# A change to a kernel

A Trainium2 kernel in Tile for eight cores. Each change is traced through the code before it is run; then its result is given, and at the end why.

## The inputs

From the reference program:

~~~python
kernel_name = 'mk_seq_postln_d2_jaxref_r4_5e042b'
~~~

The reference program's inputs, by name, type and shape, before any split over the cores:

~~~text
L0_attn_x: bfloat16 [8, 512, 256]
L0_attn_Wq: bfloat16 [256, 256]
L0_attn_bq: bfloat16 [256]
L0_attn_Wk: bfloat16 [256, 256]
L0_attn_bk: bfloat16 [256]
L0_attn_Wv: bfloat16 [256, 256]
L0_attn_bv: bfloat16 [256]
L0_attn_Wo: bfloat16 [256, 256]
L0_attn_bo: bfloat16 [256]
L0_attn_gamma: bfloat16 [256]
L0_attn_beta: bfloat16 [256]
L0_ffn_weight: bfloat16 [256, 256]
L1_attn_Wq: bfloat16 [256, 256]
L1_attn_Wkv: bfloat16 [128, 256]
L1_attn_Wproj: bfloat16 [256, 256]
L1_ffn_q_w: bfloat16 [1024, 256]
L1_ffn_k_w: bfloat16 [1024, 256]
L1_ffn_v_w: bfloat16 [64, 256, 128]
L1_ffn_o_w: bfloat16 [64, 128, 256]
L1_ffn_sel_v_w: bfloat16 [64, 256]
L1_ffn_sel_o_w: bfloat16 [64, 256]
L1_ffn_route_scale: bfloat16 [1]
~~~

## The kernel

This version passes the check below. Lines that stand in the diff are not repeated here, as marked.

~~~python
import heapq
import math
from contextlib import ExitStack as _Stack
import ml_dtypes
import numpy as np
from concourse import mybir
BF = mybir.dt.bfloat16
F32 = mybir.dt.float32
ALU = mybir.AluOpType
ACT = mybir.ActivationFunctionType
AX = mybir.AxisListType
NT = 4
CORES = ("core_a", "core_b", "hbm")
def input_shard_spec():
    return {"L0_attn_x": (CORES, None, None)}
def _const_tables():
    ident = np.eye(128, dtype=np.float32)
    p = np.arange(128)
    even = ((p // 16) % 2 == 0).astype(np.float32)
    masks = np.stack([even, 1.0 - even], axis=1)
    theta = 1.0 / 10000.0 ** (np.arange(0, 16, 2, dtype=np.float32) / 16)
    fr = np.arange(512, dtype=np.float32)[:, None] * theta[None, :]
    cos = np.concatenate([np.cos(fr), np.cos(fr)], axis=1)
# ... lines 24 to 34 stand in the diff
        tc.sbuf_pool(name="persist", bufs=1) as pp,
        tc.sbuf_pool(name="work", bufs=2) as wp,
        tc.tile_pool(name="dscr", bufs=1, space=_dram()) as dp,
        _Stack() as ltk,
        _Stack() as stk,
        tc.tile_pool(name="psc", bufs=3, space=_psum()) as psc,
        tc.tile_pool(name="pmm", bufs=3, space=_psum()) as pmm,
        tc.tile_pool(name="poa", bufs=2, space=_psum()) as poa,
    ):
        ep = stk.enter_context(tc.tile_pool(name="early", bufs=1))
        def mm():
            return pmm.tile([128, 512], F32, tag="mm", name="mm")
        def mmb():
            return pmm.tile([128, 1024], BF, tag="mm", name="mmb")
# ... lines 49 to 55 stand in the diff
        cs = consts[:, 130:].rearrange("p (n k) -> p n k", n=NT)
        def wload(name, eng, pool=None):
            w = ins[name]
            t = (pool or ep).tile([128, w.shape[0] // 128, w.shape[1]], BF, name=name + "_sb")
# ... lines 60 to 66 stand in the diff
            Y.dma_start(out=bq[:], in_=ins["L0_attn_bq"].rearrange("(k p o) -> p k o", p=128, o=1))
            bk = ep.tile([128, 2, 1], BF, name="bk")
# ... lines 69 to 85 stand in the diff
        Y.dma_start(out=sel_n[64:128, :], in_=ins["L1_ffn_sel_o_w"][:, :])
        qw_n = wload("L1_ffn_q_w", Y)
        kw_n = wload("L1_ffn_k_w", Y)
        vw = pp.tile([128, 64, 2, 128], BF, name="vw")
# ... lines 90 to 96 stand in the diff
        G.memset(ones[:], 1.0)
        ones_b = pp.tile([128, 128], BF, name="ones_b")
        G.memset(ones_b[:], 1.0)
        def tpose(dst_slices, src_slices, evac):
            n = len(src_slices)
            ps = mmb()
            for j, s in enumerate(src_slices):
                T.transpose(ps[:, 128 * j:128 * j + 128], s, ident)
            evac(dst_slices, ps[:, 0:128 * n])
        def vcopy(o, i):
            V.tensor_copy(o, i)
        def scopy(o, i):
            S.copy(o, i)
        rden_all = pp.tile([128, NT, 40], F32, name="rden_all")
        xT = ep.tile([128, 2, 512], BF, name="xT")
        for c in range(2):
            tpose(xT[:, c, :], [x_sb[:, n, 128 * c:128 * c + 128] for n in range(NT)], vcopy)
        xb = ep.tile([128, NT, 256], F32, name="xb")
        q0T = ep.tile([128, 2, 512], BF, name="q0T")
        k0T = ep.tile([128, 2, 2, 512], BF, name="k0T")
        v0 = ep.tile([128, NT, 16, 17], BF, name="v0")
        G.memset(v0[:, :, :, 16:17], 1.0)
        for c in range(2):
            ps = mm()
            for k in range(2):
                T.matmul(ps[:], lhsT=wq0[:, k, 128 * c:128 * c + 128], rhs=xT[:, k, :], start=k == 0, stop=k == 1)
            S.activation(q0T[:, c, :], ps[:], ACT.Identity, bias=bq[:, c, :])
            ps = mm()
            for k in range(2):
                T.matmul(ps[:], lhsT=wk0[:, k, 128 * c:128 * c + 128], rhs=xT[:, k, :], start=k == 0, stop=k == 1)
            V.tensor_scalar(out=k0T[:, c, 0, :], in0=ps[:], scalar1=bk[:, c, :], scalar2=mask_e, op0=ALU.add, op1=ALU.mult)
            V.tensor_scalar(out=k0T[:, c, 1, :], in0=ps[:], scalar1=bk[:, c, :], scalar2=mask_o, op0=ALU.add, op1=ALU.mult)
        def g_v0():
            for n in range(NT):
                ps = mm()
                for k in range(2):
# ... lines 133 to 143 stand in the diff
        selT = ep.tile([128, 2, 128], BF, name="selT")
        qwT = ep.tile([128, 2, 1024], BF, name="qwT")
        kwT = ep.tile([128, 2, 1024], BF, name="kwT")
        tsc = pp.tile([128, 3], F32, name="tsc")
        def g_tern():
# ... lines 149 to 187 stand in the diff
            mv = wp.tile([128, 2], F32, tag="mv", bufs=4, name="mv")
            V.bn_aggr(mv[:], st[:])
            rstd = wp.tile([128, 1], F32, tag="rstd", bufs=4, name="rstd")
            S.activation(rstd[:], mv[:, 1:2], ACT.Ln, bias=eps_t[:])
            S.activation(rstd[:], rstd[:], ACT.Exp, scale=-0.5)
            return mv, rstd
        def ln_apply(dst, src, mv, rstd):
            V.tensor_scalar(out=dst, in0=src, scalar1=mv[:, 0:1], scalar2=rstd[:], op0=ALU.subtract, op1=ALU.mult)
        def ln_apply_act(dst, src, mv, rstd):
            nb = wp.tile([128, 1], F32, tag="nb", bufs=4, name="nb")
            V.tensor_scalar(out=nb[:], in0=mv[:, 0:1], scalar1=rstd[:], scalar2=-1.0, op0=ALU.mult, op1=ALU.mult)
            S.activation(dst, src, ACT.Identity, scale=rstd[:], bias=nb[:])
        def tr_tok(src, tag):
            t = wp.tile([128, 2, 128], BF, tag=tag, name=tag)
            tpose(t[:].rearrange("p c n -> p (c n)"), [src[:, 0:128], src[:, 128:256]], vcopy)
            return t
        k1T = ep.tile([128, NT, 128], BF, name="k1T")
        v1 = ep.tile([128, NT, 4, 17], BF, name="v1")
        G.memset(v1[:, :, :, 16:17], 1.0)
        qpad = [ep.tile([128, 4, 4, 32], BF, name=f"qpad{i}") for i in range(2)]
        kpad = [ep.tile([128, 4, 32], BF, name=f"kpad{i}") for i in range(2)]
        for i in range(2):
            G.memset(qpad[i][:], 0.0)
            G.memset(kpad[i][:], 0.0)
        x3 = pp.tile([128, NT, 256], F32, name="x3")
        x3T = pp.tile([128, 2, 512], BF, name="x3T")
        qfT = pp.tile([128, 8, 512], BF, name="qfT")
        kfT = pp.tile([128, 8, 512], BF, name="kfT")
# ... lines 216 to 222 stand in the diff
            for c in range(2):
                for par in range(2):
                    p0 = ep.tile([128, 4, 4, 128], BF, tag="p0", bufs=5, name="p0")
                    p0s[c, par] = p0
                    for rg in range(4):
                        sc = psc.tile([128, 512], F32, tag="sc", name="sc")
                        for j in range(nk):
                            T.matmul(sc[:, 128 * j:128 * j + 128],
                                     lhsT=k0T[32 * rg:32 * rg + 32, c, par, 128 * j:128 * j + 128],
                                     rhs=q0T[32 * rg:32 * rg + 32, c, 128 * i:128 * i + 128],
# ... lines 233 to 243 stand in the diff
                    for rg in range(4):
                        h = c * 8 + rg * 2 + par
# ... lines 246 to 299 stand in the diff
            S.copy(v1[:, i, :, 0:16], ps[:, 320:384].rearrange("p (h d) -> p h d", d=16))
# ... lines 301 to 312 stand in the diff
            rb = wp.tile([128, 20, 16], BF, tag="rb", name="rb")
# ... lines 314 to 335 stand in the diff
            for g in range(4):
                p1 = ep.tile([128, 2, 4, 128], BF, tag="p1", bufs=6, name="p1")
                p1s.append(p1)
                for jj, j in enumerate(js):
                    sc = psc.tile([128, 512], F32, tag="sc", name="sc")
                    T.matmul(sc[:], lhsT=k1T[32 * g:32 * g + 32, j, :],
                             rhs=qT[32 * g:32 * g + 32, :, :], start=True, stop=True)
                    S.activation(p1[:, jj].rearrange("p r t -> p (r t)"), sc[:], ACT.Exp, scale=0.25)
                    if j == i:
                        pat, base, cm = [[0, 4], [1, 128]], 0, -1
                    else:
# ... lines 347 to 354 stand in the diff
                    h = g * 4 + r
# ... lines 356 to 396 stand in the diff
            S.activation(pe[:].rearrange("p g e -> p (g e)"), ps[:, 0:128], ACT.Exp, scale=-1.0)
            m1 = wp.tile([128, 16], F32, tag="m1", name="m1")
            V.tensor_reduce(out=m1[:], in_=lg[:], axis=AX.X, op=ALU.max)
            eq = wp.tile([128, 16, 8], F32, tag="eq", name="eq")
            V.tensor_tensor(out=eq[:], in0=lg[:], in1=m1[:].unsqueeze(2).to_broadcast([128, 16, 8]), op=ALU.is_ge)
            l2 = wp.tile([128, 16, 8], F32, tag="l2", name="l2")
            V.scalar_tensor_tensor(out=l2[:], in0=eq[:], scalar=-3e38, in1=lg[:], op0=ALU.mult, op1=ALU.add)
# ... lines 404 to 410 stand in the diff
            sm = wp.tile([128, 16], F32, tag="sm", name="sm")
            V.tensor_reduce(out=sm[:], in_=eq[:], axis=AX.X, op=ALU.add)
            V.tensor_scalar(out=sm[:], in0=sm[:], scalar1=1e-9, scalar2=None, op0=ALU.max)
            V.reciprocal(sm[:], sm[:])
# ... lines 415 to 427 stand in the diff
                    for h in range(4):
                        for k in range(2):
# ... lines 430 to 485 stand in the diff
                    for j in range(2):
# ... lines 487 to 541 stand in the diff
def _dram():
    from concourse import bass
    return bass.MemoryType.DRAM
~~~

## The check

Each version is built for the chip and then run in the instruction-level simulator with its race detector on. The run must end, and the outputs must be finite and agree with the reference within bounds. A version can fail by a data race, a semaphore race, a deadlock, NaN or inf, wrong values, a read of memory that it has not written, or a refusal by the build. The simulator fills memory that was never written with NaN and refuses most reads of bytes that still belong to an earlier tile. Tile gives a tile its slot at its first write; tiles of one tag take their slots in the order in which the code first writes them, while other ready work may be reordered; a deadlock over slots is found when the kernel is built.

## Change 1, to the kernel above

~~~diff
--- before.py
+++ after.py
@@ -24,11 +24,43 @@
     sin = np.concatenate([-np.sin(fr), np.sin(fr)], axis=1)
     cs = np.concatenate([cos, sin], axis=1).reshape(NT, 128, 32).transpose(1, 0, 2).reshape(128, NT * 32)
     return np.concatenate([ident, masks, cs], axis=1).astype(ml_dtypes.bfloat16)
+class _Plan:
+    def __init__(self):
+        self.free = {}
+        self.begin(0.0)
+    def begin(self, t):
+        self.cur, self.end, self.last, self.top = t, {}, None, t
+    def op(self, eng, dur):
+        t = self.cur + (0.12 if self.last not in (None, eng) else 0.0)
+        t = max(t, self.free.get(eng, 0.0)) + dur
+        self.free[eng] = self.end[eng] = self.cur = t
+        self.last = eng
+        self.top = max(self.top, t)
+class _Eng:
+    RATE = {"V": 0.85, "S": 0.84, "G": 0.85, "T": 0.52}
+    BASE = {"V": 0.07, "S": 0.08, "G": 0.15, "T": 0.0}
+    def __init__(self, plan, eng, name):
+        self._p, self._e, self._n = plan, eng, name
+    def __getattr__(self, m):
+        f = getattr(self._e, m)
+        def call(*a, **k):
+            o = k.get("out", a[0] if a else None)
+            n = math.prod(o.shape[1:])
+            d = self.BASE[self._n] + n * self.RATE[self._n] / 1000
+            if m == "reciprocal":
+                d *= 8
+            if m == "partition_broadcast":
+                d = 0.9
+            self._p.op(self._n, max(d, 0.03))
+            return f(*a, **k)
+        return call
 def kernel(tc, ins, outs):
     nc = tc.nc
+    plan = _Plan()
     out = outs[0]
     ins = {k: v[tuple(slice(None) for _ in v.shape)] for k, v in ins.items()}
-    V, S, G, T, Y = nc.vector, nc.scalar, nc.gpsimd, nc.tensor, nc.sync
+    V, S, G, T = (_Eng(plan, e, n) for e, n in ((nc.vector, "V"), (nc.scalar, "S"), (nc.gpsimd, "G"), (nc.tensor, "T")))
+    Y, SQ, GQ = nc.sync, nc.scalar, nc.gpsimd
     consts_np = _const_tables()
     consts_d = nc.inline_tensor(consts_np, name="ktab")
     with (
@@ -49,7 +81,7 @@
         x_sb = ep.tile([128, NT, 256], BF, name="x_sb")
         Y.dma_start(out=x_sb[:], in_=ins["L0_attn_x"][0].rearrange("(n p) d -> p n d", p=128))
         consts = pp.tile([128, consts_np.shape[1]], BF, name="consts")
-        S.dma_start(out=consts[:], in_=consts_d[:, :])
+        SQ.dma_start(out=consts[:], in_=consts_d[:, :])
         ident = consts[:, 0:128]
         mask_e = consts[:, 128:129]
         mask_o = consts[:, 129:130]
@@ -60,7 +92,7 @@
             eng.dma_start(out=t[:], in_=w.rearrange("(k p) n -> p k n", p=128))
             return t
         wq0 = wload("L0_attn_Wq", Y)
-        wk0 = wload("L0_attn_Wk", S)
+        wk0 = wload("L0_attn_Wk", SQ)
         wv0 = wload("L0_attn_Wv", Y)
         with nc.allow_non_contiguous_dma(reason="small bias columns"):
             bq = ep.tile([128, 2, 1], BF, name="bq")
@@ -69,17 +101,17 @@
             Y.dma_start(out=bk[:], in_=ins["L0_attn_bk"].rearrange("(k p o) -> p k o", p=128, o=1))
         rows = ep.tile([128, 4, 256], BF, name="rows")
         G.memset(rows[:, 1, :], 0.0)
-        G.dma_start(out=rows[0:1, 1, :], in_=ins["L0_attn_bo"].unsqueeze(0))
+        GQ.dma_start(out=rows[0:1, 1, :], in_=ins["L0_attn_bo"].unsqueeze(0))
         bo_row = rows[:, 1, :]
         for j, nm in ((0, "L0_attn_bv"), (2, "L0_attn_gamma"), (3, "L0_attn_beta")):
-            G.dma_start(out=rows[:, j, :], in_=ins[nm].unsqueeze(0).to_broadcast([128, 256]))
+            GQ.dma_start(out=rows[:, j, :], in_=ins[nm].unsqueeze(0).to_broadcast([128, 256]))
         bv_b, _, gam_b, bet_b = (rows[:, j, :] for j in range(4))
         rs_b = pp.tile([128, 1], BF, name="rs_b")
-        G.dma_start(out=rs_b[:], in_=ins["L1_ffn_route_scale"].unsqueeze(0).to_broadcast([128, 1]))
+        GQ.dma_start(out=rs_b[:], in_=ins["L1_ffn_route_scale"].unsqueeze(0).to_broadcast([128, 1]))
         wo0 = wload("L0_attn_Wo", Y)
-        wt_n = wload("L0_ffn_weight", S)
+        wt_n = wload("L0_ffn_weight", SQ)
         wq1_n = wload("L1_attn_Wq", Y)
-        wkv1_n = wload("L1_attn_Wkv", S)
+        wkv1_n = wload("L1_attn_Wkv", SQ)
         wp1_n = wload("L1_attn_Wproj", Y)
         sel_n = ep.tile([128, 256], BF, name="sel_n")
         Y.dma_start(out=sel_n[0:64, :], in_=ins["L1_ffn_sel_v_w"][:, :])
@@ -90,7 +122,7 @@
         vsrc = ins["L1_ffn_v_w"].rearrange("e (k p) n -> p e k n", p=128)
         for h in range(8):
             Y.dma_start(out=vw[:, 8 * h:8 * h + 8], in_=vsrc[:, 8 * h:8 * h + 8])
-        S.preload_act_table_set("natural_log_exp_and_others")
+        SQ.preload_act_table_set("natural_log_exp_and_others")
         eps_t = pp.tile([128, 1], F32, name="eps_t")
         G.memset(eps_t[:], 1e-5)
         ones = pp.tile([128, 128], F32, name="ones")
@@ -133,11 +165,11 @@
                     T.matmul(ps[:, 0:256], lhsT=xT[:, k, 128 * n:128 * n + 128], rhs=wv0[:, k, :], start=k == 0, stop=k == 1)
                 V.tensor_tensor(out=v0[:, n, :, 0:16], in0=ps[:, 0:256].rearrange("p (h d) -> p h d", h=16),
                                 in1=bv_b.rearrange("p (h d) -> p h d", h=16), op=ALU.add)
-                yield 1.0
+                yield 0.2
         def g_xb():
             for n in range(NT):
                 G.tensor_tensor(out=xb[:, n], in0=x_sb[:, n], in1=bet_b, op=ALU.add)
-                yield 3.0
+                yield 0.2
         ternT = ep.tile([128, 2, 256], BF, name="ternT")
         wqkv1T = ep.tile([128, 2, 384], BF, name="wqkv1T")
         wp1T = ep.tile([128, 2, 256], BF, name="wp1T")
@@ -149,39 +181,39 @@
             wabs = ep.tile([128, 512], BF, tag="wabs", name="wabs")
             asum = ep.tile([128, 1], F32, name="asum")
             S.activation(wabs[:], wt_n[:].rearrange("p k n -> p (k n)"), ACT.Abs, accum_out=asum[:])
-            yield 1.0
+            yield 0.2
             ps = mm()
             T.matmul(ps[:, 0:1], lhsT=ones[:], rhs=asum[:], start=True, stop=True)
             V.tensor_scalar(out=tsc[:, 0:1], in0=ps[:, 0:1], scalar1=1.0 / 65536.0, scalar2=1e-5, op0=ALU.mult, op1=ALU.max)
             V.tensor_scalar(out=tsc[:, 1:2], in0=tsc[:, 0:1], scalar1=0.5, scalar2=None, op0=ALU.mult)
             V.tensor_scalar(out=tsc[:, 2:3], in0=tsc[:, 0:1], scalar1=-0.5, scalar2=None, op0=ALU.mult)
-            yield 1.0
+            yield 0.2
             tern = ep.tile([128, 2, 256], BF, name="tern")
             tneg = ep.tile([128, 2, 256], BF, tag="tneg", name="tneg")
             V.tensor_scalar(out=tneg[:], in0=wt_n[:], scalar1=tsc[:, 2:3], scalar2=None, op0=ALU.is_lt)
             V.tensor_scalar(out=tern[:], in0=wt_n[:], scalar1=tsc[:, 1:2], scalar2=None, op0=ALU.is_gt)
             V.tensor_tensor(out=tern[:], in0=tern[:], in1=tneg[:], op=ALU.subtract)
-            yield 2.0
+            yield 0.2
             for c in range(2):
                 tpose(ternT[:, c, :], [tern[:, r, 128 * c:128 * c + 128] for r in range(2)], vcopy)
-                yield 1.0
+                yield 0.2
         def g_w1():
             for c in range(2):
                 tpose(wqkv1T[:, c, :], [wq1_n[:, 0, 128 * c:128 * c + 128], wq1_n[:, 1, 128 * c:128 * c + 128],
                                         wkv1_n[:, 0, 128 * c:128 * c + 128]], scopy)
-                yield 1.0
+                yield 0.2
             for c in range(2):
                 tpose(wp1T[:, c, :], [wp1_n[:, r, 128 * c:128 * c + 128] for r in range(2)], scopy)
-                yield 1.0
+                yield 0.2
             tpose(selT[:].rearrange("p c n -> p (c n)"), [sel_n[:, 0:128], sel_n[:, 128:256]], scopy)
-            yield 1.0
+            yield 0.2
         def g_wqk():
             for dst, src in ((kwT, kw_n), (qwT, qw_n)):
                 for c in range(2):
                     for r0 in (0, 4):
                         tpose(dst[:, c, 128 * r0:128 * r0 + 512],
                               [src[:, r, 128 * c:128 * c + 128] for r in range(r0, r0 + 4)], scopy)
-                        yield 1.0
+                        yield 0.2
         def ln_stats(src):
             st = wp.tile([128, 6], F32, tag="st", bufs=4, name="st")
             V.bn_stats(st[:], src)
@@ -216,7 +248,7 @@
         vf = pp.tile([128, NT, 8, 129], BF, name="vf")
         G.memset(vf[:, :, :, 128:129], 1.0)
         gT = pp.tile([128, 512], BF, name="gT")
-        god = dp.tile([2, 64, 256], BF, name="god")
+        god = dp.tile([NT, 128, 128], BF, name="god")
         def g_main(i):
             nk = i + 1
             p0s = {}
@@ -233,11 +265,11 @@
                                      start=True, stop=True)
                         S.activation(p0[:, rg, 0:nk, :], sc[:, 0:128 * nk].rearrange("p (j t) -> p j t", t=128),
                                      ACT.Exp, scale=0.25)
-                        yield 0.06 + 0.107 * nk
+                        yield "T"
                     G.affine_select(out=p0[:, :, i, :], in_=p0[:, :, i, :],
                                     pattern=[[0, 4], [1, 128]], compare_op=ALU.is_ge, fill=0.0,
                                     base=0, channel_multiplier=-1)
-            yield 0.8
+            yield 0.2
             av = mm()
             for c in range(2):
                 for par in range(2):
@@ -246,54 +278,54 @@
                         for j in range(nk):
                             T.matmul(av[:, 17 * h:17 * h + 17], lhsT=p0s[c, par][:, rg, j, :], rhs=v0[:, j, h, :],
                                      start=j == 0, stop=j == nk - 1)
-            yield 0.5 + 0.4 * nk
+            yield 0.2
             avv = av[:, 0:272].rearrange("p (h d) -> p h d", d=17)
             rd = rden_all[:, i, 0:16]
             V.reciprocal(rd.unsqueeze(2), avv[:, :, 16:17])
             o = wp.tile([128, 16, 16], BF, tag="o0", name="o0")
             V.tensor_tensor(out=o[:], in0=avv[:, :, 0:16], in1=rd.unsqueeze(2).to_broadcast([128, 16, 16]), op=ALU.mult)
-            yield 1.0
+            yield 0.2
             oT = tr_tok(o[:].rearrange("p h d -> p (h d)"), "o0T")
-            yield 0.8
+            yield 0.2
             ps = mm()
             for k in range(2):
                 T.matmul(ps[:, 0:256], lhsT=oT[:, k, :], rhs=wo0[:, k, :], start=k == 0, stop=False)
             T.matmul(ps[:, 0:256], lhsT=ones_b[:], rhs=bo_row, start=False, stop=True)
-            yield 0.7
+            yield 0.2
             mv, rstd = ln_stats(ps[:, 0:256])
             y = wp.tile([128, 256], F32, tag="y0", name="y0")
             V.scalar_tensor_tensor(out=y[:], in0=ps[:, 0:256], scalar=mv[:, 0:1], in1=gam_b, op0=ALU.subtract, op1=ALU.mult)
-            yield 1.2
+            yield 0.2
             pre = wp.tile([128, 256], F32, tag="pre", name="pre")
             V.scalar_tensor_tensor(out=pre[:], in0=y[:], scalar=rstd[:], in1=xb[:, i, :], op0=ALU.mult, op1=ALU.add)
             mv, rstd = ln_stats(pre[:])
-            yield 1.6
+            yield 0.2
             x1 = wp.tile([128, 256], BF, tag="x1", name="x1")
             ln_apply(x1[:], pre[:], mv, rstd)
             x1r = wp.tile([128, 256], F32, tag="x1r", name="x1r")
             ln_apply_act(x1r[:], pre[:], mv, rstd)
-            yield 0.5
+            yield 0.2
             x1T = tr_tok(x1[:], "x1T")
-            yield 0.8
+            yield 0.2
             ps = mm()
             for k in range(2):
                 T.matmul(ps[:, 0:256], lhsT=x1T[:, k, :], rhs=ternT[:, k, :], start=k == 0, stop=k == 1)
-            yield 0.6
+            yield 0.2
             pre = wp.tile([128, 256], F32, tag="pre", name="pre")
             V.scalar_tensor_tensor(out=pre[:], in0=ps[:, 0:256], scalar=tsc[:, 0:1], in1=x1r[:], op0=ALU.mult, op1=ALU.add)
             mv, rstd = ln_stats(pre[:])
-            yield 1.6
+            yield 0.2
             x2 = wp.tile([128, 256], BF, tag="x2", name="x2")
             ln_apply(x2[:], pre[:], mv, rstd)
             x2r = wp.tile([128, 256], F32, tag="x2r", name="x2r")
             ln_apply_act(x2r[:], pre[:], mv, rstd)
-            yield 0.5
+            yield 0.2
             x2T = tr_tok(x2[:], "x2T")
-            yield 0.8
+            yield 0.2
             ps = mm()
             for k in range(2):
                 T.matmul(ps[:, 0:384], lhsT=x2T[:, k, :], rhs=wqkv1T[:, k, :], start=k == 0, stop=k == 1)
-            yield 0.6
+            yield 0.2
             qk = ps[:, 0:320].rearrange("p (h d) -> p h d", d=16)
             sq = wp.tile([128, 20, 16], F32, tag="sq", name="sq")
             S.activation(sq[:], qk, ACT.Square)
@@ -301,12 +333,12 @@
             ss = wp.tile([128, 20], F32, tag="ss", name="ss")
             V.tensor_reduce(out=ss[:], in_=sq[:], axis=AX.X, op=ALU.add)
             V.tensor_scalar(out=ss[:], in0=ss[:], scalar1=2.0 ** -60, scalar2=None, op0=ALU.max)
-            yield 1.0
+            yield 0.2
             S.activation(ss[:], ss[:], ACT.Ln)
             S.activation(ss[:], ss[:], ACT.Exp, scale=0.5)
             V.tensor_scalar(out=ss[:], in0=ss[:], scalar1=1e-6, scalar2=None, op0=ALU.add)
             V.reciprocal(ss[:], ss[:])
-            yield 1.1
+            yield 0.2
             qn = wp.tile([128, 20, 16], BF, tag="qn", name="qn")
             V.tensor_tensor(out=qn[:], in0=qk, in1=ss[:].unsqueeze(2).to_broadcast([128, 20, 16]), op=ALU.mult)
             ra = wp.tile([128, 20, 16], BF, tag="ra", name="ra")
@@ -314,22 +346,22 @@
             V.tensor_tensor(out=ra[:], in0=qn[:], in1=cs[:, i, 0:16].unsqueeze(1).to_broadcast([128, 20, 16]), op=ALU.mult)
             V.tensor_tensor(out=rb[:, :, 0:8], in0=qn[:, :, 8:16], in1=cs[:, i, 16:24].unsqueeze(1).to_broadcast([128, 20, 8]), op=ALU.mult)
             V.tensor_tensor(out=rb[:, :, 8:16], in0=qn[:, :, 0:8], in1=cs[:, i, 24:32].unsqueeze(1).to_broadcast([128, 20, 8]), op=ALU.mult)
-            yield 1.2
+            yield 0.2
             qp, kp = qpad[i % 2], kpad[i % 2]
             V.tensor_tensor(out=qp[:, :, :, 0:16].rearrange("p r g d -> p g r d"),
                             in0=ra[:, 0:16, :].rearrange("p (g r) d -> p g r d", g=4),
                             in1=rb[:, 0:16, :].rearrange("p (g r) d -> p g r d", g=4), op=ALU.add)
             V.tensor_tensor(out=kp[:, :, 0:16], in0=ra[:, 16:20, :], in1=rb[:, 16:20, :], op=ALU.add)
-            yield 0.5
+            yield 0.2
             qT = wp.tile([128, 4, 128], BF, tag="q1T", name="q1T")
             pst = mmb()
             for r in range(4):
                 T.transpose(pst[:, 128 * r:128 * r + 128], qp[:, r].rearrange("p g d -> p (g d)"), ident)
             T.transpose(pst[:, 512:640], kp[:].rearrange("p g d -> p (g d)"), ident)
-            yield 0.6
+            yield 0.2
             V.tensor_copy(qT[:].rearrange("p r t -> p (r t)"), pst[:, 0:512])
             S.copy(k1T[:, i, :], pst[:, 512:640])
-            yield 0.6
+            yield 0.2
             js = [i] if i == 0 else [i - 1, i]
             nj = len(js)
             p1s = []
@@ -347,8 +379,8 @@
                         pat, base, cm = [[0, 4], [-1, 128]], -1, 1
                     G.affine_select(out=p1[:, jj], in_=p1[:, jj], pattern=pat, compare_op=ALU.is_ge,
                                     fill=0.0, base=base, channel_multiplier=cm)
-                    yield 0.55
-            yield 1.0
+                    yield "T"
+            yield 0.2
             av = mm()
             for g in range(4):
                 for r in range(4):
@@ -356,41 +388,41 @@
                     for jj, j in enumerate(js):
                         T.matmul(av[:, 17 * h:17 * h + 17], lhsT=p1s[g][:, jj, r, :], rhs=v1[:, j, g, :],
                                  start=jj == 0, stop=jj == nj - 1)
-            yield 1.0
+            yield 0.2
             avv = av[:, 0:272].rearrange("p (h d) -> p h d", d=17)
             rd = rden_all[:, i, 16:32]
             V.reciprocal(rd.unsqueeze(2), avv[:, :, 16:17])
             o = wp.tile([128, 16, 16], BF, tag="o1", name="o1")
             V.tensor_tensor(out=o[:], in0=avv[:, :, 0:16], in1=rd.unsqueeze(2).to_broadcast([128, 16, 16]), op=ALU.mult)
-            yield 0.9
+            yield 0.2
             oT = tr_tok(o[:].rearrange("p h d -> p (h d)"), "o1T")
-            yield 0.8
+            yield 0.2
             ps = mm()
             for k in range(2):
                 T.matmul(ps[:, 0:256], lhsT=oT[:, k, :], rhs=wp1T[:, k, :], start=k == 0, stop=k == 1)
-            yield 0.6
+            yield 0.2
             pre = wp.tile([128, 256], F32, tag="pre", name="pre")
             V.tensor_tensor(out=pre[:], in0=ps[:, 0:256], in1=x2r[:], op=ALU.add)
             mv, rstd = ln_stats(pre[:])
-            yield 1.5
+            yield 0.2
             x3b = wp.tile([128, 256], BF, tag="x3b", name="x3b")
             ln_apply(x3b[:], pre[:], mv, rstd)
             ln_apply_act(x3[:, i, :], pre[:], mv, rstd)
-            yield 0.6
+            yield 0.2
             ts = slice(128 * i, 128 * i + 128)
             tpose(x3T[:, :, ts], [x3b[:, 0:128], x3b[:, 128:256]],
                   lambda o_, i_: V.tensor_copy(o_, i_.rearrange("p (c n) -> p c n", c=2)))
             x3l = wp.tile([128, 256], BF, tag="x3l", name="x3l")
             V.tensor_tensor(out=x3l[:], in0=x3[:, i, :], in1=x3b[:], op=ALU.subtract)
-            yield 0.8
+            yield 0.2
             x3lT = tr_tok(x3l[:], "x3lT")
-            yield 0.8
+            yield 0.2
             ps = mm()
             for k in range(2):
                 T.matmul(ps[:, 0:128], lhsT=x3T[:, k, ts], rhs=selT[:, k, :], start=k == 0, stop=False)
             for k in range(2):
                 T.matmul(ps[:, 0:128], lhsT=x3lT[:, k, :], rhs=selT[:, k, :], start=False, stop=k == 1)
-            yield 0.6
+            yield 0.2
             lg = wp.tile([128, 16, 8], F32, tag="lg", name="lg")
             V.tensor_copy(lg[:].rearrange("p g e -> p (g e)"), ps[:, 0:128])
             pe = wp.tile([128, 16, 8], F32, tag="pe", name="pe")
@@ -404,7 +436,7 @@
             m2 = wp.tile([128, 16], F32, tag="m2", name="m2")
             V.tensor_reduce(out=m2[:], in_=l2[:], axis=AX.X, op=ALU.max)
             V.tensor_tensor(out=eq[:], in0=lg[:], in1=m2[:].unsqueeze(2).to_broadcast([128, 16, 8]), op=ALU.is_ge)
-            yield 1.6
+            yield 0.2
             V.tensor_scalar(out=pe[:], in0=pe[:], scalar1=1.0, scalar2=None, op0=ALU.add)
             V.reciprocal(pe[:], pe[:])
             V.tensor_tensor(out=eq[:], in0=eq[:], in1=pe[:], op=ALU.mult)
@@ -415,13 +447,16 @@
             V.tensor_scalar(out=sm[:], in0=sm[:], scalar1=rs_b[:], scalar2=None, op0=ALU.mult)
             gt = wp.tile([128, 16, 8], BF, tag="gt", name="gt")
             V.tensor_tensor(out=gt[:], in0=eq[:], in1=sm[:].unsqueeze(2).to_broadcast([128, 16, 8]), op=ALU.mult)
-            yield 2.4
+            yield 0.2
             pst = mmb()
             T.transpose(pst[:, 0:128], gt[:].rearrange("p g e -> p (g e)"), ident)
             V.tensor_copy(gT[:, ts], pst[:, 0:128])
-            Y.dma_start(out=god[i // 2, :, 128 * (i % 2):128 * (i % 2) + 128], in_=gT[64:128, ts])
-            yield 0.8
-            heapq.heappush(chains, (clock[0] + 2.5, next(seq), g_v(i)))
+            Y.dma_start(out=god[i], in_=gT[:, ts])
+            yield 0.2
+            vq.append((plan.cur + 2.5, i))
+            if not vbusy:
+                vbusy.append(1)
+                push(plan.cur + 2.5, 1.5, g_v())
             for wT, dst in ((kwT, kfT), (qwT, qfT)):
                 for h0 in (0, 4):
                     ps = mm()
@@ -430,56 +465,90 @@
                             T.matmul(ps[:, 128 * h:128 * h + 128], lhsT=wT[:, k, 128 * (h0 + h):128 * (h0 + h) + 128],
                                      rhs=x3T[:, k, ts], start=k == 0, stop=k == 1)
                     S.copy(dst[:, h0:h0 + 4, ts], ps[:].rearrange("p (h t) -> p h t", h=4))
-                    yield 1.0
-        vfree = [0.0]
-        def g_v(i):
-            ts = slice(128 * i, 128 * i + 128)
-            for hh in range(2):
-                ps = poa.tile([128, 512], F32, tag="acc", name="vacc")
-                for h4 in range(4):
-                    while vfree[0] > clock[0]:
-                        yield vfree[0] - clock[0] + 0.01
-                    vfree[0] = clock[0] + 1.2
-                    h = hh * 4 + h4
-                    if h % 2 == 0:
-                        row = wp.tile([1, 16, 128], BF, tag="row", bufs=2, name="row")
-                        Y.dma_start(out=row[:], in_=gT[8 * h:8 * h + 16, ts])
-                    gb = wp.tile([128, 8, 128], BF, tag="gb", bufs=2, name="gb")
-                    G.partition_broadcast(gb[:].rearrange("p e t -> p (e t)"),
-                                          row[0:1, 8 * (h % 2):8 * (h % 2) + 8, :].rearrange("p e t -> p (e t)"))
-                    xg = wp.tile([128, 2, 8, 128], BF, tag="xg", bufs=2, name="xg")
-                    V.tensor_tensor(out=xg[:], in0=x3T[:, :, ts].unsqueeze(2).to_broadcast([128, 2, 8, 128]),
-                                    in1=gb[:].unsqueeze(1).to_broadcast([128, 2, 8, 128]), op=ALU.mult)
-                    for e in range(8):
+                    yield 0.2
+        vq, vbusy, vdone, parked = [], [], [], []
+        def g_v():
+            while vq:
+                t, i = vq.pop(0)
+                if t > plan.cur:
+                    yield t - plan.cur
+                ts = slice(128 * i, 128 * i + 128)
+                for hh in range(2):
+                    ps = poa.tile([128, 512], F32, tag="acc", name="vacc")
+                    for h4 in range(4):
+                        h = hh * 4 + h4
+                        if h % 2 == 0:
+                            gb = wp.tile([128, 2, 8, 128], BF, tag="gb", bufs=2, name="gb")
+                            Y.dma_start(out=gb[:].rearrange("p h e t -> p (h e t)"),
+                                        in_=god[i, 8 * h:8 * h + 16, :].rearrange("e t -> (e t)").unsqueeze(0).to_broadcast([128, 2048]))
+                        xg = wp.tile([128, 2, 8, 128], BF, tag="xg", bufs=2, name="xg")
                         for k in range(2):
-                            T.matmul(ps[:, 128 * h4:128 * h4 + 128], lhsT=xg[:, k, e, :], rhs=vw[:, 8 * h + e, k, :],
-                                     start=e == 0 and k == 0, stop=e == 7 and k == 1)
-                    yield 0.0
-                S.copy(vf[:, i, hh * 4:hh * 4 + 4, 0:128], ps[:].rearrange("p (h d) -> p h d", h=4))
-        chains, clock = [], [0.0]
+                            V.tensor_tensor(out=xg[:, k], in0=x3T[:, k, ts].unsqueeze(1).to_broadcast([128, 8, 128]),
+                                            in1=gb[:, h % 2], op=ALU.mult)
+                            yield "V"
+                        for e in range(8):
+                            for k in range(2):
+                                T.matmul(ps[:, 128 * h4:128 * h4 + 128], lhsT=xg[:, k, e, :], rhs=vw[:, 8 * h + e, k, :],
+                                         start=e == 0 and k == 0, stop=e == 7 and k == 1)
+                        yield "V"
+                    S.copy(vf[:, i, hh * 4:hh * 4 + 4, 0:128], ps[:].rearrange("p (h d) -> p h d", h=4))
+                vdone.append(i)
+                yield "V"
+            vbusy.clear()
+            if len(vdone) == NT:
+                for off, g in parked:
+                    push(plan.top, off, g)
+        heap = []
         seq = iter(range(10**9))
-        for t, g in ((5.0, g_v0()), (8.0, g_main(0)), (9.5, g_xb()), (10.5, g_main(1)), (11.5, g_tern()), (15.0, g_main(2)),
-                     (18.0, g_w1()), (23.0, g_main(3)), (25.0, g_wqk())):
-            heapq.heappush(chains, (t, next(seq), g))
-        while chains:
-            clock[0], _, g = heapq.heappop(chains)
-            try:
-                dt = next(g)
-            except StopIteration:
-                continue
-            heapq.heappush(chains, (clock[0] + dt, next(seq), g))
-        stk.close()
-        lp = ltk.enter_context(tc.tile_pool(name="late", bufs=1, reuse_waits="tile"))
-        ow = lp.tile([128, 64, 256], BF, name="ow")
-        osrc = ins["L1_ffn_o_w"].rearrange("e p d -> p e d")
-        for h in range(8):
-            Y.dma_start(out=ow[:, 8 * h:8 * h + 8], in_=osrc[:, 8 * h:8 * h + 8])
-        wctx = {}
-        def stage_att(qh, heads=range(8)):
-            qs = slice(256 * qh, 256 * qh + 256)
-            for h in heads:
-                gb = lp.tile([128, 8, 256], BF, tag="gbo", bufs=2, name="gbo")
-                Y.dma_start(out=gb[:], in_=god[qh, 8 * h:8 * h + 8, :].unsqueeze(0).to_broadcast([128, 8, 256]))
+        early = [0]
+        def push(t, off, g):
+            heapq.heappush(heap, (t + off, next(seq), t, off, g))
+        def run():
+            while heap:
+                _, _, t, off, g = heapq.heappop(heap)
+                plan.begin(t)
+                try:
+                    r = next(g)
+                except StopIteration:
+                    continue
+                if r == "park":
+                    if len(vdone) < NT:
+                        parked.append((off, g))
+                    else:
+                        push(plan.cur, off, g)
+                elif isinstance(r, str):
+                    push(plan.end.get(r, plan.cur), off, g)
+                else:
+                    push(plan.top + r, off, g)
+        late = {}
+        def early_chain(g):
+            early[0] += 1
+            yield from g
+            early[0] -= 1
+            if early[0]:
+                return
+            stk.close()
+            lp = ltk.enter_context(tc.tile_pool(name="late", bufs=1, reuse_waits="tile"))
+            late["lp"] = lp
+            ow = lp.tile([128, 64, 256], BF, name="ow")
+            late["ow"] = ow
+            osrc = ins["L1_ffn_o_w"].rearrange("e p d -> p e d")
+            for h in range(8):
+                Y.dma_start(out=ow[:, 8 * h:8 * h + 8], in_=osrc[:, 8 * h:8 * h + 8])
+            push(plan.cur, 0.0, g_att())
+            push(plan.cur + 1.0, 0.0, g_att())
+        heads = [(qh, h) for qh in range(2) for h in range(8)]
+        mine = pp.tile([128, NT, 256], BF, name="mine")
+        oacc, wctx = {}, {}
+        oq, obusy = [], []
+        def g_att():
+            lp = late["lp"]
+            while heads:
+                qh, h = heads.pop(0)
+                qs = slice(256 * qh, 256 * qh + 256)
+                gb = lp.tile([128, 2, 8, 128], BF, tag="gbo", bufs=2, name="gbo")
+                Y.dma_start(out=gb[:].rearrange("p n e t -> p n (e t)"),
+                            in_=god[2 * qh:2 * qh + 2, 64 + 8 * h:72 + 8 * h, :].rearrange("n e t -> n (e t)").unsqueeze(0).to_broadcast([128, 2, 1024]))
                 pf = lp.tile([128, NT, 256], BF, tag="pf", bufs=2, name="pf")
                 for j2 in range(2):
                     sc = psc.tile([128, 2, 256], F32, tag="sc", name="sc")
@@ -487,55 +556,72 @@
                         T.matmul(sc[:, j, :], lhsT=kfT[:, h, 128 * (2 * j2 + j):128 * (2 * j2 + j) + 128],
                                  rhs=qfT[:, h, qs], start=True, stop=True)
                     S.activation(pf[:, 2 * j2:2 * j2 + 2, :], sc[:], ACT.Exp, scale=1.0 / math.sqrt(128.0))
+                    yield "T" if j2 == 0 else 0.1
+                yield "park"
                 av = mm()
                 for q in range(2):
                     for j in range(NT):
                         T.matmul(av[:, 129 * q:129 * q + 129], lhsT=pf[:, j, 128 * q:128 * q + 128], rhs=vf[:, j, h, :],
                                  start=j == 0, stop=j == NT - 1)
+                yield 0.1
                 avv = av[:, 0:258].rearrange("p (q d) -> p q d", q=2)
                 rd = rden_all[:, 2 * qh:2 * qh + 2, 32 + h:33 + h]
                 V.reciprocal(rd, avv[:, :, 128:129])
                 ctx = wp.tile([128, 2, 128], BF, tag="ctx", name="ctx")
                 V.tensor_tensor(out=ctx[:], in0=avv[:, :, 0:128], in1=rd.to_broadcast([128, 2, 128]), op=ALU.mult)
+                yield 0.1
                 pst = mmb()
                 for q in range(2):
                     T.transpose(pst[:, 128 * q:128 * q + 128], ctx[:, q, :], ident)
+                yield 0.1
                 ctxT = wp.tile([128, 256], BF, tag="ctxT", name="ctxT")
                 S.copy(ctxT[:], pst[:, 0:256])
+                yield 0.1
                 for q in range(2):
-                    wc = lp.tile([128, 8, 128], BF, tag="wc", bufs=18, name="wc")
+                    wc = lp.tile([128, 8, 128], BF, tag="wc", bufs=14, name="wc")
                     cq = slice(128 * q, 128 * q + 128)
-                    V.tensor_tensor(out=wc[:], in0=ctxT[:, cq].unsqueeze(1).to_broadcast([128, 8, 128]), in1=gb[:, :, cq], op=ALU.mult)
+                    V.tensor_tensor(out=wc[:], in0=ctxT[:, cq].unsqueeze(1).to_broadcast([128, 8, 128]), in1=gb[:, q], op=ALU.mult)
                     wctx[2 * qh + q, h] = wc
-        mine = pp.tile([128, NT, 256], BF, name="mine")
-        oacc = {}
-        def stage_o(i, heads=range(8)):
-            if i not in oacc:
-                oacc[i] = poa.tile([128, 512], F32, tag="acc", name="oacc")
-            ps = oacc[i][:, 0:256]
-            for h in heads:
+                    lag = 0 if q == 0 or qh == 0 else 3
+                    if h >= lag:
+                        oq.append((2 * qh + q, h - lag))
+                    if h == 7:
+                        oq.extend((2 * qh + q, hh) for hh in range(8 - lag, 8))
+                if not obusy:
+                    obusy.append(1)
+                    push(plan.cur + 0.1, 0.3, g_o())
+                yield 0.1
+        def g_o():
+            ow = late["ow"]
+            while oq:
+                i, h = oq.pop(0)
+                if i not in oacc:
+                    oacc[i] = poa.tile([128, 512], F32, tag="acc", name="oacc")
+                ps = oacc[i][:, 0:256]
                 for e in range(8):
                     T.matmul(ps, lhsT=wctx[i, h][:, e, :], rhs=ow[:, 8 * h + e, :],
                              start=h == 0 and e == 0, stop=h == 7 and e == 7)
-            if 7 not in heads:
-                return
+                if h == 7:
+                    push(plan.cur + 0.1, -1.0, g_out(i))
+                yield 0.0
+            obusy.clear()
+        def g_out(i):
             pre = wp.tile([128, 256], F32, tag="pre", name="pre")
-            V.tensor_tensor(out=pre[:], in0=ps, in1=x3[:, i, :], op=ALU.add)
+            V.tensor_tensor(out=pre[:], in0=oacc[i][:, 0:256], in1=x3[:, i, :], op=ALU.add)
             mv, rstd = ln_stats(pre[:])
             ln_apply(mine[:, i, :], pre[:], mv, rstd)
-            ev = lp.tile([128, 8, 256], BF, tag="ev", bufs=1, name="ev")
+            yield 0.1
+            ev = late["lp"].tile([128, 8, 256], BF, tag="ev", bufs=2, name="ev")
             with tc.collective(replica_groups=[list(range(8))], shared_outs=[ev[:]], sems=1) as cc:
                 (recv,) = cc.sems
                 cc.remote_dma_broadcast_einops(ev[:], mine[:, i, :], remote_sem=recv, repeat="R p f -> S p R f")
                 cc.wait_inc(recv, 16, acquire=[ev[:]])
             Y.dma_start(out=out[:, 128 * i:128 * i + 128, :].rearrange("r p d -> p r d"), in_=ev[:])
-        stage_att(0)
-        for i in range(2):
-            for c in range(4):
-                stage_att(1, [4 * i + c])
-                stage_o(i, [2 * c, 2 * c + 1])
-        stage_o(2)
-        stage_o(3)
+        plan.free.clear()
+        for t, off, g in ((5.0, 0.0, g_v0()), (7.0, 0.0, g_main(0)), (8.5, 4.0, g_xb()), (8.0, 1.0, g_main(1)), (9.0, 1.0, g_tern()),
+                          (9.0, 2.0, g_main(2)), (12.0, 4.0, g_w1()), (10.0, 3.0, g_main(3)), (25.0, 4.0, g_wqk())):
+            push(t, off, early_chain(g))
+        run()
 def _psum():
     from concourse import bass
     return bass.MemoryType.PSUM
~~~

### Trace

1. Hunks in order:
 - `_Plan`/`_Eng`: build-time cost model; V, S, G, T become wrappers. Y, SQ, GQ are raw engines.
 - DMA issues and the table preload move to SQ/GQ; same tiles.
 - Yields in `g_v0`, `g_xb`, `g_tern`, `g_w1`, `g_wqk` become 0.2.
 - `god` becomes [4,128,128] in DRAM.
 - `g_main`: yields 0.2 or "T"; whole `gT[:, ts]` written to `god[i]`; a `vq` entry replaces a per-i chain.
 - `g_v`: `row` and the partition broadcast go; `gb` (tag gb, 2 slots) is loaded from `god`; `xg` written per k.
 - New heap with (t, off), `early_chain`, `park`, `g_att`, `g_o`, `g_out`; `wc` 18 to 14 slots, `ev` 1 to 2.
 - New start list: main(0) at 7, main(1) at 8+1, main(2) at 9+2, main(3) at 10+3.

2. Wrapper legality. `o = k.get("out", a[0] if a else None)` finds the output for `bn_stats(st[:], …)`, `matmul(ps[:], …)` and the keyword forms. The call then forwards the arguments unchanged. The engines behind the letters are the same, so no operand rule changes here.

3. `god`. The write `god[i]` <- `gT[:, ts]` is 128 rows of 128. `g_v` reads rows 8h to 8h+16 for even h: 0..16 first, 48..64 last. `g_att` reads 64+8h to 72+8h: 64..72 first, 120..128 last. Every row read has been written by an earlier line of the same i, and all four i precede `g_att`, because it is pushed only when `early[0]` returns to 0. These bounds hold.

4. Space. In wp, `row` (4096 B × 2) goes and `gb` grows by 2048 B × 2: net −4096 B. In late, `wc` falls by 4 × 2048 B and `ev` grows by 4096 B: net −4096 B. PSUM stays at 3+3+2 banks. No growth.

5. Does `early_chain` close "early" too soon, since it counts only on first resume? The last start is g_wqk at key 29. The main chains are alive by then, each needing dozens of stages, so the count does not touch 0 before it. `g_v` uses wp, pp, dp and poa only, so closing early beneath it is harmless.

6. `acc` slots. `oacc` appears only after `park` lets the heads through, when `vdone` has 4 entries, so vacc and oacc do not overlap in code. oacc[2] follows oacc[0], whose reader `g_out(0)` is pushed with off −1.0. `wc`: the lag of 3 for i = 3 holds few tiles against 14. Nothing closes a cycle there.

7. Now the order in which the four main chains write tag `p0`. The unchanged line is `p0 = ep.tile([128, 4, 4, 128], BF, tag="p0", bufs=5, name="p0")`. Each chain makes four (c, par), stores them in `p0s`, and the reader `lhsT=p0s[c, par][:, rg, j, :]` comes only after all four, in the av block. So in emitted order a chain's av block reads none of its tiles until its fourth exists. Before the change, score yields were `0.06 + 0.107 * nk`: main(1) starts at 10.5 and needs 16 × 0.274 = 4.4, ending near 14.9, before main(2) at 15.0; main(2) needs 16 × 0.381 = 6.1, ending near 21.1, before 23.0. Groups of four stayed whole.

8. The new heap by hand. A score step runs nk matmuls of 128 columns (0.067 each), then S, and `yield "T"` pushes at the T end. After rg = 3 the resumed step runs `G.affine_select` on 512 elements (0.15 + 0.435 = 0.585), then goes straight into the next group's T op with the 0.12 handoff. So each group boundary costs about 0.7 in model time.
 - main(0), t = 7: T is free near 7.03. Group 1 ends near 7.3; group 2 starts near 8.0, group 3 near 9.2, group 4 near 10.3. Its `p0` tiles 1 to 3 are emitted by key 8.6, and the fourth near key 9.6.
 - main(1), key 9 (t = 8): T is already reserved to about 9.29, so its first step ends near 9.42, key 10.42. Its first `p0` is written here.
 - main(1) step 2 ends near 10.6, key 11.6. main(2) pops at key 11 and writes its first `p0`.

9. When does main(1) write its fourth `p0`? It needs 12 steps of 0.133 and three boundaries of 0.7. Even with T never contended from t = 8, the twelfth step ends at 8 + 1.6 + 2 × 0.7 = 11.0, key 12.0. With the reservations of step 8, step 2 ends at 10.6 instead, so step 4 ends near 10.9, step 8 near 12.1, step 12 near 13.3, key about 14.3. main(3) pops at key 13. Further T use by main(0)'s av and by main(2) only delays main(1).

10. Might main(1) still fit? Main(2)'s first step reserves T beyond 10.3, and its next key carries off 2.0, so its second group falls near or after key 13.5. This gives a `p0` first-write order such as 0, 1, 0 or 0, 0, 1, then 2, 1, 3, 1, with main(1)'s fourth still to come. Small shifts in model time permute these, but main(2)'s first and main(3)'s first both precede main(1)'s fourth.

11. Slots. main(0)'s four plus main(1)'s first fill five. main(0) can complete: its fourth precedes main(2)'s first. Its av reads free four slots. They go in first-write order to main(2)#1, main(1)#2, main(3)#1 and main(1)#3 (in some permutation, or with main(2)#2 among them). Five slots are then held: three or fewer of main(1), the rest of main(2) and main(3). No chain has four, so likely no av can run, and no tile of the tag is released. The next `p0` write, on S, then likely waits for a slot whose release needs a later `p0` write.

12. Can reordering dissolve it? Other ready work may move ahead, but first writes within a tag keep code order, so likely not. The Trainium skill does not say anything that would lift it.

13. Weighing. DRAM bounds, space, `acc` and head order close. The `p0` cycle is found at the build, before any simulated access, and outranks the rest. The remaining uncertainty is the hand-run heap arithmetic: main(1)'s fourth group would have to pop before key 13, about one unit earlier than traced. Forecast: a deadlock over the `p0` slots.

Verdict before the run: it deadlocks (chance of passing: 14 in 100).

### Result

The version read memory that it had not written, or went out of bounds.

~~~text
concourse.bass_interp.WorkerFailure: Worker process crashed during simulation: 1 (exit code 1), 2 (exit code 1), 3 (exit code 1), 4 (exit code 1), 5 (exit code 1), 6 (exit code 1), 7 (exit code 1), 8 (exit code 1)
Worker 1 raised RuntimeError: Attempt to read data for sbuf tensor qwT_210 (id: 37) accessed memory that's uninitialized
(The other workers' errors are in this exception's `raised`, and on stderr.)
~~~

## Trying a fix

Worker 1's message says that `qwT_210` was read while uninitialized; all eight workers crashed. The build passed, so no slot deadlock occurred. `qwT` is written only by `g_wqk`, whose start `(25.0, 4.0, g_wqk())` gives it key 29, and it fills `kwT` in four steps first. `g_main` reads both weights in its last loop, and the heap alone orders the two. The change cut its waits to `yield 0.2` and starts `g_main(0)` at 7.0, so that read is emitted before the writes. Tile cannot make an earlier read wait for a later write. The repair is to put every `g_wqk` write before that loop. A guard there does so whatever the modelled times, and disturbs fewer steps than a new start time. `k1T[:, i - 1]` rests on the same unguarded order between main chains.

~~~diff
--- before.py
+++ after.py
@@ -208,4 +208,5 @@
             tpose(selT[:].rearrange("p c n -> p (c n)"), [sel_n[:, 0:128], sel_n[:, 128:256]], scopy)
             yield 0.2
+        wqk_ready, k1_ready = [], []
         def g_wqk():
             for dst, src in ((kwT, kw_n), (qwT, qw_n)):
@@ -215,4 +216,5 @@
                               [src[:, r, 128 * c:128 * c + 128] for r in range(r0, r0 + 4)], scopy)
                         yield 0.2
+            wqk_ready.append(1)
         def ln_stats(src):
             st = wp.tile([128, 6], F32, tag="st", bufs=4, name="st")
@@ -362,5 +364,8 @@
             V.tensor_copy(qT[:].rearrange("p r t -> p (r t)"), pst[:, 0:512])
             S.copy(k1T[:, i, :], pst[:, 512:640])
-            yield 0.2
+            k1_ready.append(i)
+            yield 0.2
+            while i and i - 1 not in k1_ready:
+                yield 0.2
             js = [i] if i == 0 else [i - 1, i]
             nj = len(js)
@@ -458,4 +463,6 @@
                 vbusy.append(1)
                 push(plan.cur + 2.5, 1.5, g_v())
+            while not wqk_ready:
+                yield 0.2
             for wT, dst in ((kwT, kfT), (qwT, qfT)):
                 for h0 in (0, 4):
~~~

The last loop of each main chain now follows all eight `g_wqk` steps, and `k1T` reads follow the earlier chain's write. A waiting chain emits nothing and `g_wqk` depends on no main chain, so the heap advances. No tile or byte is added. The risk is that the moved steps permute later first writes, such as those of `p1`, into a slot cycle, or that a fault in the unrun late part now shows. Both look less likely than a pass. Chance of passing: 80 in 100.

The patched version passed the check.

The run confirms that the patched version builds and passes; it was not run on a chip. The `wqk_ready` guard cures the fault: `g_wqk` is now emitted in full before either weight is read. It gives up emitting the `kwT` matmuls before `qwT` is filled. The `k1_ready` guard was not tested alone and may never wait. `v0`, `xb`, `tsc`, `ternT`, `wqkv1T`, `wp1T` and `selT` still rest on estimated times.

## Why change 1 failed

Tile derives dependencies from the emitted order, so a tile's writer must be emitted before its reader.

Before the change only the printed start times and yields kept that order. They put chain 0 at the loop over both weights near clock 43.7 (8 + 16 × 0.167 + 33.0), while `g_wqk` ran its eight transpose steps at clocks 25 to 32.

A chip would be harmed: by the code, the matmul multiplies whatever bytes the weight's slot held, and the later `scopy` writes merely wait for that read.

The trace in hindsight. Step 5 came closest: it used "The last start is g_wqk at key 29" only to decide when "early" closes, and never asked who reads `kwT` and `qwT`. Only step 3 asked whether a write in one generator comes before a read in another, and only of `god`. The old start times and yields, summed, show a former margin of over 11 units, held by nothing except those numbers.

The `p0` deadlock of steps 11 to 13 is refuted: the build finished and the simulator ran. Step 13 is also wrong to call the hand-run heap arithmetic of `p0` the remaining uncertainty, since the order of the `g_wqk` writes was never checked. The patched version keeps the whole start list, and passes. Which hand-computed key or slot assumption failed, no run shows; step 10 conceded that small shifts permute the order but held main(2)'s and main(3)'s first writes ahead of main(1)'s fourth, and steps 11 to 13 built the forecast on that.

To carry over. When a change re-times build-time generators that share tiles, list each tile written in one generator and read in another, and check that the write still comes first in the emitted order. Where only estimated times put it there, work the order out again after the change, or add a guard that holds whatever the times are.
